# A change to a kernel

A Trainium2 kernel in Tile for eight cores. Each change is traced through the code before it is run; then its result is given, and at the end why.

## The inputs

From the reference program:

~~~python
kernel_name = 'mk_adaln_d1_jaxref_r8_9aa6c8'
~~~

The reference program's inputs, by name, type and shape, before any split over the cores:

~~~text
L0_attn_u: bfloat16 [4, 512, 256]
L0_attn_W_in: bfloat16 [4640, 256]
L0_attn_conv_w: bfloat16 [4352, 1, 4]
L0_attn_conv_b: bfloat16 [4352]
L0_attn_z_bias: bfloat16 [256]
L0_attn_D: bfloat16 [32]
L0_attn_W_out: bfloat16 [256, 256]
L0_ffn_W1: bfloat16 [1024, 256]
L0_ffn_W2: bfloat16 [256, 1024]
L0_ffn_W3: bfloat16 [1024, 256]
L0_c: bfloat16 [4, 256]
L0_wmod: bfloat16 [256, 1536]
~~~

## The kernel

This version passes the check below.

~~~python
import numpy as np
import ml_dtypes
from concourse import mybir
import concourse.bass as bass
from concourse.libnrt import (
    TRN2_NUM_CORES_PER_NODE,
    PhysicalAddress,
    get_dma_mask_from_physical,
    logical_to_physical_core_id,
)
AF = mybir.ActivationFunctionType
ALU = mybir.AluOpType
BF = mybir.dt.bfloat16
F32 = mybir.dt.float32
NODE = TRN2_NUM_CORES_PER_NODE
GROUP = [list(range(8))]
EPS = 1e-5
C_IDENT, C_DM, C_TM, C_END1 = 0, 128, 160, 224
C_U, C_TRI, C_O, C_ONE, C_BLK, C_END2 = 0, 128, 256, 384, 512, 528
def _constants():
    p = np.arange(128)
    k, m = p[:, None], p[None, :]
    same = (k // 64) == (m // 64)
    a = np.zeros((128, C_END1), np.float32)
    a[:, C_IDENT:C_DM] = k == m
    a[:, C_DM:C_TM] = (k % 32) == np.arange(32)[None, :]
    a[:, C_TM:C_END1] = (k % 64) <= np.arange(64)[None, :]
    b = np.zeros((128, C_END2), np.float32)
    b[:, C_U:C_TRI] = same & (k > m)
    b[:, C_TRI:C_O] = same & (k <= m)
    b[:, C_O:C_ONE] = same
    b[:, C_ONE:C_BLK] = 1.0
    b[:, C_BLK:C_END2] = (k // 64) == (np.arange(16)[None, :] // 8)
    h = np.array([[1.0]])
    while h.shape[0] < 128:
        h = np.block([[h, h], [h, -h]])
    h8 = h[:8, :8]
    h8k = np.einsum("ij,dc->dijc", h8, np.eye(32)).reshape(32, 2048)
    return [t.astype(ml_dtypes.bfloat16) for t in (a, b, h, h8k)]
def _ranks(node_id_4):
    phys = [logical_to_physical_core_id(lg, node_id_4, trn_type="TRN2") for lg in range(NODE)]
    return {phys[lg]: (lg, phys) for lg in range(NODE)}
def _spread(mask, start, n):
    es = [e for e in range(16) if mask >> e & 1]
    return sum(1 << es[(start + i) % len(es)] for i in range(n))
def input_shard_spec():
    batch = ("core_a", "core_b")
    every = ("core_a", "core_b", "hbm")
    return {
        "L0_attn_u": (batch, None, None),
        "L0_c": (batch, None),
        "L0_attn_z_bias": ("hbm",),
        "L0_attn_D": ("hbm",),
        "L0_ffn_W1": (every, None),
        "L0_ffn_W3": (every, None),
        "L0_ffn_W2": (every, None),
    }
def kernel(tc, ins, outs):
    ET = mybir.EngineType
    with (
        tc.sbuf_pool(name="sb", bufs=1) as sb,
        tc.psum_pool(name="pa", bufs=2) as pa,
        tc.psum_pool(name="pb", bufs=4) as pb,
        tc.psum_pool(name="pc", bufs=2) as pc,
    ):
        with tc.manual_schedule(engines={ET.PE, ET.Activation, ET.DVE, ET.Pool}):
            _body(tc, ins, outs, sb, pa, pb, pc)
def _body(tc, ins, outs, sb, pa, pb, pc):
    nc = tc.nc
    V, S, G, PE = nc.vector, nc.scalar, nc.gpsimd, nc.tensor
    u = ins["L0_attn_u"]
    W = ins["L0_attn_W_in"]
    k1d, k2d, khd, k8d = [nc.inline_tensor(t, name=f"kc{i}") for i, t in enumerate(_constants())]
    def T(shape, dt, name):
        return sb.tile(shape, dt, name=name)
    def PA():
        return pa.tile([128, 512], F32, name="pa_t", tag="pa_t")
    def PB():
        return pb.tile([128, 512], F32, name="pb_t", tag="pb_t")
    def PC():
        return pc.tile([128, 512], F32, name="pc_t", tag="pc_t")
    def PCb():
        return pc.tile([128, 1024], BF, name="pc_t", tag="pc_t")
    def PBb():
        return pb.tile([128, 1024], BF, name="pb_t", tag="pb_t")
    def PAb():
        return pa.tile([128, 1024], BF, name="pa_t", tag="pa_t")
    K1 = T([128, C_END1], BF, "K1")
    K2 = T([128, C_END2], BF, "K2")
    HAD = T([128, 128], BF, "HAD")
    K8 = T([32, 8, 256], BF, "K8")
    x_t = T([128, 4, 256], BF, "x_t")
    crow = T([2, 128], BF, "crow")
    wm = T([128, 2, 1536], BF, "wm")
    WB = T([128, 8, 256], BF, "WB")
    WC = T([128, 8, 256], BF, "WC")
    Wx = T([128, 256], BF, "Wx")
    Wz = T([128, 256], BF, "Wz")
    WA = T([16, 256], BF, "WA")
    cw = T([17, 512], BF, "cw")
    cb = T([17, 128], BF, "cb")
    zb = T([1, 128], BF, "zb")
    Db = T([128, 16], BF, "Db")
    W1 = T([128, 256], BF, "W1")
    W3 = T([128, 256], BF, "W3")
    W2 = T([32, 1024], BF, "W2")
    WO = T([128, 2, 256], BF, "WO")
    xo = T([128, 2, 256], BF, "xo")
    wmv = ins["L0_wmod"][:, :].rearrange("(k p) n -> p k n", p=128)
    cwd = ins["L0_attn_conv_w"]
    cbd = ins["L0_attn_conv_b"]
    D = nc.sync.dma_start
    E = nc.gpsimd.dma_start
    S.dma_start(out=K1[:], in_=k1d[:, :])
    D(out=x_t[:], in_=u[0].rearrange("(t p) d -> p t d", p=128))
    S.dma_start(out=crow[:], in_=ins["L0_c"][:, :].rearrange("o (k p) -> (o k) p", p=128))
    S.dma_start(out=wm[:, :, 0:512], in_=wmv[:, :, 0:512])
    S.preload_act_table_set("natural_log_exp_and_others")
    hs = nc.sync.partition_id() % 2
    hg = nc.gpsimd.partition_id() % 2
    def wrows(off, n):
        return W[bass.ds(hs * n + off, n), :]
    wbv = W[bass.ds(hs * 1024 + 256, 1024), :].rearrange("(n p) d -> p n d", p=128)
    wcv = W[bass.ds(hs * 1024 + 2304, 1024), :].rearrange("(n p) d -> p n d", p=128)
    D(out=WB[:, 0:4], in_=wbv[:, 0:4])
    D(out=WA[:], in_=wrows(4608, 16))
    D(out=Wx[:], in_=wrows(0, 128))
    D(out=WB[:, 4:8], in_=wbv[:, 4:8])
    def load_cw(src, g, q, h):
        rows = cwd[bass.ds(h * 1024 + 256 + 2048 * src + 512 * g, 512), :, :]
        q(
            out=cw[src * 8 + g * 4:src * 8 + g * 4 + 4, :].rearrange("j (i q) -> j i q", i=4),
            in_=rows.rearrange("(i j r) o k -> j i (r o k)", i=4, j=4),
        )
    E(out=cb[16:17, :], in_=cbd[bass.ds(hg * 128, 128)].rearrange("(a q) -> a q", a=1))
    for src in range(2):
        E(
            out=cb[src * 8:src * 8 + 8, :],
            in_=cbd[bass.ds(hg * 1024 + 256 + 2048 * src, 1024)].rearrange("(t q) -> t q", q=128),
        )
    E(out=cw[16:17, :], in_=cwd[bass.ds(hg * 128, 128), :, :].rearrange("(a r) o k -> a (r o k)", a=1))
    load_cw(0, 0, D, hs)
    load_cw(0, 1, D, hs)
    load_cw(1, 0, D, hs)
    load_cw(1, 1, D, hs)
    D(out=K2[:], in_=k2d[:, :])
    D(out=WC[:], in_=wcv)
    D(out=W1[:], in_=ins["L0_ffn_W1"][:, :])
    D(out=W3[:], in_=ins["L0_ffn_W3"][:, :])
    D(out=W2[:], in_=ins["L0_ffn_W2"][:, :])
    D(out=K8[:].rearrange("p a b -> p (a b)"), in_=k8d[:, :])
    D(out=HAD[:], in_=khd[:, :])
    D(out=Wz[:], in_=wrows(4352, 128))
    E(out=zb[:], in_=ins["L0_attn_z_bias"][:].rearrange("(a q) -> a q", a=1))
    E(out=Db[:], in_=ins["L0_attn_D"][:].partition_broadcast(128))
    D(out=wm[:, :, 512:1536], in_=wmv[:, :, 512:1536])
    D(out=WO[:], in_=ins["L0_attn_W_out"][:, :].rearrange("(k p) c -> p k c", p=128))
    D(
        out=xo[:],
        in_=u[0].rearrange("(q h p) d -> h p q d", q=2, h=2)[bass.ds(hs, 1)].rearrange("h p q d -> p (h q) d"),
    )
    ident = K1[:, C_IDENT:C_DM]
    DM = K1[:, C_DM:C_TM]
    TM = K1[:, C_TM:C_END1]
    Um = K2[:, C_U:C_TRI]
    TRIm = K2[:, C_TRI:C_O]
    OBD = K2[:, C_O:C_ONE]
    ONE = K2[:, C_ONE:C_BLK]
    BLK = K2[:, C_BLK:C_END2]
    P = T([128, 17, 520], BF, "P")
    XC = T([128, 17, 512], BF, "XC")
    og = T([128, 8, 2, 256], BF, "og")
    wrm = T([128, 512], BF, "wrm")
    nhalf = T([128, 4], F32, "nhalf")
    epsb = T([128, 1], F32, "epsb")
    V.memset(wrm[:], 0.0)
    V.memset(epsb[:], EPS)
    G.memset(nhalf[:], -0.5)
    G.memset(P[:, :, 0:3], 0.0)
    V.memset(og[:].rearrange("p r q d -> p (r q d)").bitcast(F32), 0.0)
    def warm(n, alloc):
        w = alloc()
        for _ in range(n):
            PE.matmul(w[:], lhsT=wrm[:, 0:128], rhs=wrm[:], start=True, stop=True)
    warm(9, PC)
    sc = T([128, 2], BF, "sc")
    scb = T([128, 2, 128], BF, "scb")
    modv = T([128, 8], F32, "modv")
    def modvec(half):
        mvp = PC()
        for vi in range(2):
            for dc in range(2):
                col = vi * 2 + dc
                v0 = half * 768 + vi * 256 + dc * 128
                for k in range(2):
                    PE.matmul(
                        mvp[:, col:col + 1], lhsT=wm[:, k, v0:v0 + 128], rhs=sc[:, k:k + 1],
                        start=(k == 0), stop=(k == 1),
                    )
        c0 = half * 4
        V.tensor_copy(modv[:, c0:c0 + 2], mvp[:, 0:2])
        V.tensor_scalar(modv[:, c0 + 2:c0 + 4], in0=mvp[:, 2:4], scalar1=1.0, scalar2=None, op0=ALU.add)
    WTx = T([128, 2, 128], BF, "WTx")
    WTz = T([128, 2, 128], BF, "WTz")
    WTA = T([128, 2, 16], BF, "WTA")
    WTB = T([128, 2, 1024], BF, "WTB")
    WTC = T([128, 2, 1024], BF, "WTC")
    def small_T(dst, src, n, eng="v", alloc=None):
        tp = (alloc or PCb)()
        for k in range(2):
            PE.transpose(tp[:, k * n:k * n + n], src[:n, k * 128:k * 128 + 128], ident[:n, :n])
        o = dst[:].rearrange("p k n -> p (k n)")
        if eng == "v":
            V.tensor_copy(o, tp[:, :2 * n])
        else:
            S.copy(o, tp[:, :2 * n])
    def big_T(dst, src, g, eng, alloc=None):
        for k in range(2):
            tp = (alloc or PCb)()
            for i in range(4):
                PE.transpose(tp[:, i * 128:i * 128 + 128], src[:, g * 4 + i, k * 128:k * 128 + 128], ident)
            o = dst[:, k, g * 512:g * 512 + 512].rearrange("p (j i r) -> p i j r", i=4, j=4)
            s_ = tp[:, 0:512].rearrange("p (i j r) -> p i j r", i=4, j=4)
            if eng[k] == "v":
                V.tensor_copy(o, s_)
            else:
                S.copy(o, s_)
    e1 = T([2, 128], F32, "e1")
    sc2 = T([2, 128], BF, "sc2")
    st1 = T([128, 4, 6], F32, "st1")
    mv1 = T([128, 4, 2], F32, "mv1")
    rs1 = T([128, 4], F32, "rs1")
    xh = T([128, 4, 256], BF, "xh")
    hT = T([128, 2, 512], BF, "hT")
    S.activation(e1[:], crow[:], AF.Exp, scale=-1.0)
    V.bn_stats(st1[:, 0, :], x_t[:, 0, :])
    V.bn_stats(st1[:, 1, :], x_t[:, 1, :])
    V.tensor_scalar(e1[:], in0=e1[:], scalar1=1.0, scalar2=1e18, op0=ALU.add, op1=ALU.min)
    S.activation(e1[:], e1[:], AF.Ln)
    S.activation(e1[:], e1[:], AF.Exp, scale=-1.0)
    V.bn_stats(st1[:, 2, :], x_t[:, 2, :])
    V.bn_stats(st1[:, 3, :], x_t[:, 3, :])
    for t in range(4):
        V.bn_aggr(mv1[:, t, :], st1[:, t, :])
    S.activation(rs1[:], mv1[:, :, 1], AF.Ln, bias=epsb[:])
    S.activation(rs1[:], rs1[:], AF.Exp, scale=-0.5)
    V.tensor_tensor(sc2[:], in0=e1[:], in1=crow[:], op=ALU.mult)
    def xhat(t, eng):
        eng.tensor_scalar(
            xh[:, t, :], in0=x_t[:, t, :], scalar1=mv1[:, t, 0:1], scalar2=rs1[:, t:t + 1],
            op0=ALU.subtract, op1=ALU.mult,
        )
    tp = PCb()
    PE.transpose(tp[:, 0:2], sc2[:], ident[:2, :2])
    xhat(3, G)
    xhat(0, V)
    V.tensor_copy(sc[:], tp[:, 0:2])
    G.tensor_copy(scb[:], sc[:].unsqueeze(2).to_broadcast([128, 2, 128]))
    xhat(1, V)
    xhat(2, V)
    modvec(0)
    big_T(WTB, WB, 0, "sv")
    small_T(WTA, WA, 16)
    small_T(WTx, Wx, 128, "s")
    warm(2, PA)
    htp = [PCb(), PAb()]
    for t in (0, 1, 2, 3):
        for dc in range(2):
            PE.transpose(htp[dc][:, t * 128:t * 128 + 128], xh[:, t, dc * 128:dc * 128 + 128], ident)
    V.tensor_scalar(
        hT[:, 0, :], in0=htp[0][:, 0:512], scalar1=modv[:, 2:3], scalar2=modv[:, 0:1], op0=ALU.mult, op1=ALU.add
    )
    S.activation(hT[:, 1, :], htp[1][:, 0:512], AF.Identity, scale=modv[:, 3:4], bias=modv[:, 1:2])
    cwT = T([128, 4, 18], BF, "cwT")
    cbT = T([128, 17], F32, "cbT")
    dg = T([128, 4, 16, 32], BF, "dg")
    dgx = T([128, 4, 128], BF, "dgx")
    cwp = PCb()
    for k in range(4):
        PE.transpose(cwp[:, k * 18:k * 18 + 17], cw[:].rearrange("g (q k) -> g k q", k=4)[:, k], ident[:17, :17])
    PE.transpose(cwp[:, 80:97], cb[:], ident[:17, :17])
    V.tensor_copy(cwT[:, :, 0:17], cwp[:, 0:72].rearrange("p (k g) -> p k g", k=4)[:, :, 0:17])
    V.tensor_copy(cbT[:], cwp[:, 80:97])
    def diag(gg, eng):
        eng.tensor_tensor(
            dg[:, :, gg * 4:gg * 4 + 4, :],
            in0=DM.unsqueeze(1).unsqueeze(1).to_broadcast([128, 4, 4, 32]),
            in1=cwT[:, :, gg * 4:gg * 4 + 4].unsqueeze(3).to_broadcast([128, 4, 4, 32]), op=ALU.mult,
        )
    diag(0, V)
    share = T([128, 768], BF, "share")
    fw = T([128, 8, 768], BF, "fw")
    hin = T([128, 256], BF, "hin")
    def ffn_weights():
        tp = PBb()
        for wi, w_ in enumerate((W1, W3)):
            for k in range(2):
                PE.transpose(tp[:, (wi * 2 + k) * 128:(wi * 2 + k) * 128 + 128], w_[:, k * 128:k * 128 + 128], ident)
        S.copy(share[:, 0:512], tp[:, 0:512])
        hp = PB()
        for i in range(8):
            PE.matmul(hp[:, 0:256], lhsT=W2[:, i * 128:i * 128 + 128], rhs=K8[:, i, :], start=(i == 0), stop=(i == 7))
        S.copy(hin[:], hp[:, 0:256])
    def ffn_weights2():
        hp = PC()
        PE.matmul(hp[:, 0:256], lhsT=HAD[:], rhs=hin[:], start=True, stop=True)
        S.activation(share[:, 512:768], hp[:, 0:256], AF.Copy, scale=1.0 / 32.0)
    def ffn_share():
        with tc.collective(replica_groups=GROUP, shared_outs=[fw[:]], sems=1) as cc:
            cc.remote_dma_broadcast_einops(fw[:], share[:], remote_sem=cc.sems[0], repeat="R p f -> S p R f")
            cc.wait_inc(cc.sems[0], 16, acquire=[fw[:]])
    DVE_P = ()
    ring = [0]
    def PR():
        ring[0] += 1
        return PA() if ring[0] % 2 else PC()
    def project(slot, lhs):
        ps = PR()
        for k in range(2):
            PE.matmul(ps[:], lhsT=lhs(k), rhs=hT[:, k, :], start=(k == 0), stop=(k == 1))
        if slot in DVE_P:
            V.tensor_copy(P[:, slot, 3:515], ps[:])
        else:
            S.copy(P[:, slot, 3:515], ps[:])
    def project_group(gg, js=range(4)):
        WT, g = (WTB, gg) if gg < 2 else (WTC, gg - 2)
        for j in js:
            c0 = g * 512 + j * 128
            project(gg * 4 + j, lambda k: WT[:, k, c0:c0 + 128])
    def bias_evac(s_, src, eng):
        if eng == "v":
            V.tensor_scalar(XC[:, s_, :], in0=src[:], scalar1=cbT[:, s_:s_ + 1], scalar2=None, op0=ALU.add)
        else:
            S.activation(XC[:, s_, :], src[:], AF.Identity, bias=cbT[:, s_:s_ + 1])
    def conv_group(gg, eng):
        cv = [PB() for _ in range(4)]
        for k in range(4):
            for i in range(4):
                for j in range(4):
                    PE.matmul(
                        cv[i][32 * j:32 * j + 32, :],
                        lhsT=dg[32 * i:32 * i + 32, k, gg * 4 + j, :],
                        rhs=P[32 * i:32 * i + 32, gg * 4 + j, k:k + 512],
                        start=(k == 0), stop=(k == 3),
                    )
        for i in range(4):
            bias_evac(gg * 4 + i, cv[i], eng[i])
    adt = T([128, 4, 16], BF, "adt")
    ap_ = PC()
    for t in range(4):
        for k in range(2):
            PE.matmul(
                ap_[:, t * 16:t * 16 + 16], lhsT=hT[:, k, t * 128:t * 128 + 128], rhs=WTA[:, k, :],
                start=(k == 0), stop=(k == 1),
            )
    t1 = T([128, 64], F32, "t1")
    t2 = T([128, 64], F32, "t2")
    S.activation(t1[:], ap_[:, 0:64], AF.Abs)
    V.tensor_scalar(t2[:], in0=ap_[:, 0:64], scalar1=0.0, scalar2=None, op0=ALU.max)
    S.activation(t1[:], t1[:], AF.Exp, scale=-1.0)
    S.activation(t1[:], t1[:], AF.Ln, bias=1.0)
    V.scalar_tensor_tensor(
        adt[:].rearrange("p t h -> p (t h)"), in0=t1[:], scalar=-1.0, in1=t2[:], op0=ALU.mult, op1=ALU.subtract
    )
    R = T([128, 4, 16, 64], BF, "R")
    def rtile(t, eng):
        eng.tensor_tensor(
            R[:, t], in0=TM.unsqueeze(1).to_broadcast([128, 16, 64]),
            in1=adt[:, t, :].unsqueeze(2).to_broadcast([128, 16, 64]), op=ALU.mult,
        )
    for t in range(4):
        rtile(t, G)
    project_group(0)
    diag(1, V)
    big_T(WTB, WB, 1, "vv")
    diag(2, V)
    V.tensor_tensor(
        dgx[:], in0=ident.unsqueeze(1).to_broadcast([128, 4, 128]),
        in1=cwT[:, :, 16:17].to_broadcast([128, 4, 128]), op=ALU.mult,
    )
    conv_group(0, "vvvv")
    project_group(1)
    project(16, lambda k: WTx[:, k, :])
    L = T([128, 8, 512], BF, "L")
    def lidx(g, e, cpp):
        return g * 4 + cpp * 2 + e
    def decay(cpp, g, e):
        sg = PR()
        PE.matmul(
            sg[:], lhsT=Um,
            rhs=R[:, 2 * cpp:2 * cpp + 2, 8 * g:8 * g + 8, :].rearrange("p c (t e) l -> p e c t l", e=2)[:, e],
            start=True, stop=True,
        )
        li = lidx(g, e, cpp)
        S.activation(L[:, li, :], sg[:], AF.Exp)
        G.tensor_tensor(
            L[:, li, :].rearrange("p (s l) -> p s l", l=64),
            in0=L[:, li, :].rearrange("p (s l) -> p s l", l=64),
            in1=TM.unsqueeze(1).to_broadcast([128, 8, 64]), op=ALU.mult,
        )
    dp = PC()
    for i, m_ in enumerate((Um, TRIm)):
        PE.matmul(dp[:, i * 64:i * 64 + 64], lhsT=m_, rhs=adt[:].rearrange("p t h -> p (t h)"), start=True, stop=True)
    av = adt[:].rearrange("p t (i e) -> p e t i", e=2)
    for e in range(2):
        for par in range(2):
            PE.matmul(
                dp[64 * e:64 * e + 64, 128 + 32 * par:160 + 32 * par],
                lhsT=OBD[:, 64 * par:64 * par + 64], rhs=av[:, e], start=True, stop=True,
            )
    dec = T([128, 2, 4, 16], F32, "dec")
    decH = T([128, 2, 4, 8], F32, "decH")
    S.activation(dec[:].rearrange("p a t h -> p (a t h)"), dp[:, 0:128], AF.Exp)
    S.activation(decH[:].rearrange("p r t i -> p (r t i)"), dp[:, 128:192], AF.Exp)
    gs = T([128, 512], F32, "gs")
    gm = T([128, 512], F32, "gm")
    gab = T([128, 2, 256], BF, "gab")
    W2g = T([128, 8, 8, 32], BF, "W2g")
    WoT = T([128, 2, 256], BF, "WoT")
    def gates():
        gp = PB()
        for vi, v0 in enumerate((512, 1280)):
            for k in range(2):
                PE.matmul(
                    gp[:, vi * 256:vi * 256 + 256], lhsT=scb[:, k, :], rhs=wm[:, k, v0:v0 + 256],
                    start=(k == 0), stop=(k == 1),
                )
        V.tensor_scalar(gs[:], in0=gp[:], scalar1=0.0, scalar2=2.0, op0=ALU.is_ge, op1=ALU.mult)
        S.activation(gm[:], gp[:], AF.Abs)
        V.tensor_scalar(gm[:], in0=gm[:], scalar1=0.25, scalar2=None, op0=ALU.max)
        V.scalar_tensor_tensor(
            gab[:].rearrange("p a d -> p (a d)"), in0=gs[:], scalar=1.0, in1=gm[:], op0=ALU.subtract, op1=ALU.mult
        )
    def wo_t():
        tp = PBb()
        for s_ in range(2):
            for k in range(2):
                PE.transpose(tp[:, s_ * 256 + k * 128:s_ * 256 + k * 128 + 128], WO[:, k, s_ * 128:s_ * 128 + 128], ident)
        V.tensor_tensor(
            WoT[:], in0=tp[:, 0:512].rearrange("p (s d) -> p s d", s=2),
            in1=gab[:, 0:1].to_broadcast([128, 2, 256]), op=ALU.mult,
        )
    def w2gate():
        for i in range(0, 8, 2):
            V.tensor_tensor(
                W2g[:, i:i + 2],
                in0=fw[:, :, 512 + i * 32:512 + i * 32 + 64].rearrange("p r (i d) -> p i r d", i=2),
                in1=gab[:, 1].rearrange("p (r d) -> p r d", r=8).unsqueeze(1).to_broadcast([128, 2, 8, 32]),
                op=ALU.mult,
            )
    xtok = T([128, 4, 16, 8], BF, "xtok")
    xd = T([128, 4, 16, 8], BF, "xd")
    xD = T([128, 4, 16, 8], BF, "xD")
    def conv_x():
        cx = PB()
        for k in range(4):
            PE.matmul(cx[:], lhsT=dgx[:, k, :], rhs=P[:, 16, k:k + 512], start=(k == 0), stop=(k == 3))
        bias_evac(16, cx, "v")
    def x_tok():
        tp = PBb()
        for t in range(4):
            PE.transpose(tp[:, t * 128:t * 128 + 128], XC[:, 16, t * 128:t * 128 + 128], ident)
        V.tensor_copy(xtok[:].rearrange("p t h q -> p (t h q)"), tp[:, 0:512])
        V.tensor_tensor(
            xd[:].rearrange("p t h q -> p (t h) q"), in0=xtok[:].rearrange("p t h q -> p (t h) q"),
            in1=dec[:, 0].rearrange("p t h -> p (t h)").unsqueeze(2).to_broadcast([128, 64, 8]), op=ALU.mult,
        )
    def x_skip():
        G.tensor_tensor(
            xD[:], in0=xtok[:],
            in1=Db[:].unsqueeze(1).unsqueeze(3).to_broadcast([128, 4, 16, 8]), op=ALU.mult,
        )
    decay(0, 0, 0)
    decay(0, 0, 1)
    conv_x()
    gates()
    big_T(WTC, WC, 0, "ss", PBb)
    wo_t()
    x_tok()
    diag(3, V)
    small_T(WTz, Wz, 128, "v", PBb)
    modvec(1)
    decay(1, 0, 0)
    decay(1, 0, 1)
    ffn_weights()
    big_T(WTC, WC, 1, "vs", PBb)
    conv_group(1, "vsvs")
    ffn_weights2()
    decay(0, 1, 0)
    decay(0, 1, 1)
    project_group(2, (0, 1))
    ffn_share()
    x_skip()
    Bt = T([128, 4, 1024], BF, "Bt")
    def btok(t, eng):
        tp = PBb()
        for i in range(8):
            PE.transpose(tp[:, i * 128:i * 128 + 128], XC[:, i, t * 128:t * 128 + 128], ident)
        if eng == "v":
            V.tensor_copy(Bt[:, t, :], tp[:])
        else:
            S.copy(Bt[:, t, :], tp[:])
    btok(0, "v")
    btok(1, "v")
    project_group(2, (2, 3))
    btok(2, "v")
    decay(1, 1, 0)
    decay(1, 1, 1)
    btok(3, "v")
    stb = [PC(), PC()]
    for t in range(4):
        for i in range(8):
            for par in range(2):
                PE.matmul(
                    stb[par][:, t * 128 + i * 16:t * 128 + i * 16 + 16],
                    lhsT=Bt[64 * par:64 * par + 64, t, i * 128:i * 128 + 128],
                    rhs=xd[64 * par:64 * par + 64, t, 2 * i:2 * i + 2, :],
                    start=True, stop=True,
                )
    Sm = T([128, 4, 2, 8, 16], F32, "Sm")
    for par in range(2):
        V.tensor_tensor(
            Sm[:, :, par], in0=stb[par][:].rearrange("p (t i q) -> p t i q", t=4, i=8),
            in1=BLK.unsqueeze(1).unsqueeze(1).to_broadcast([128, 4, 8, 16]), op=ALU.mult,
        )
    Hb = T([128, 8, 128], BF, "Hb")
    Hf = [T([128, 128], F32, f"Hf{c}") for c in range(3)]
    smv = Sm[:].rearrange("p t r i q -> p (t r) (i q)")
    def hstep(c):
        if c == 0:
            G.tensor_copy(Hb[:, 1, :], smv[:, 0])
            return
        prev = smv[:, 0] if c == 1 else Hf[(c - 1) % 3][:]
        cur = Hf[c % 3][:]
        G.tensor_tensor(
            cur.rearrange("p (i q) -> p i q", q=16), in0=prev.rearrange("p (i q) -> p i q", q=16),
            in1=decH[:, c % 2, c // 2, :].unsqueeze(2).to_broadcast([128, 8, 16]), op=ALU.mult,
        )
        G.tensor_tensor(cur, in0=cur, in1=smv[:, c], op=ALU.add)
        G.tensor_copy(Hb[:, c + 1, :], cur)
    MT = T([128, 8, 512], BF, "MT")
    ST = T([128, 2, 512], BF, "ST")
    def scores(cpp, g, alloc, stage=()):
        sp = [alloc(), alloc()]
        for c in range(2):
            for t in range(4):
                i = g * 4 + t
                for par in range(2):
                    tok = (2 * cpp + c) * 128 + par * 64
                    for e in range(2):
                        s0 = (c * 4 + t) * 64
                        PE.matmul(
                            sp[e][64 * par:64 * par + 64, s0:s0 + 64],
                            lhsT=XC[64 * e:64 * e + 64, i, tok:tok + 64],
                            rhs=XC[64 * e:64 * e + 64, 8 + i, tok:tok + 64],
                            start=True, stop=True,
                        )
        for e in range(2):
            li = lidx(g, e, cpp)
            if e in stage:
                S.copy(ST[:, cpp, :], sp[e][:])
                V.tensor_tensor(MT[:, li, :], in0=ST[:, cpp, :], in1=L[:, li, :], op=ALU.mult)
            else:
                V.tensor_tensor(MT[:, li, :], in0=sp[e][:], in1=L[:, li, :], op=ALU.mult)
    y1 = T([128, 4, 16, 8], BF, "y1")
    xy = T([128, 4, 16, 8], BF, "xy")
    def inter(q):
        yi = PA()
        if q == 0:
            V.memset(yi[0:64, 0:128], 0.0)
        for c in range(max(1, 4 * q), 4 * q + 4):
            par, t = c % 2, c // 2 - 2 * q
            for i in range(8):
                PE.matmul(
                    yi[64 * par:64 * par + 64, t * 128 + i * 16:t * 128 + i * 16 + 16],
                    lhsT=XC[:, 8 + i, c * 64:c * 64 + 64], rhs=Hb[:, c, i * 16:i * 16 + 16],
                    start=True, stop=True,
                )
        ts = slice(2 * q, 2 * q + 2)
        V.tensor_tensor(
            y1[:, ts].rearrange("p t h q -> p (t h) q"), in0=yi[:, 0:256].rearrange("p (a q) -> p a q", q=8),
            in1=dec[:, 1, ts].rearrange("p t h -> p (t h)").unsqueeze(2).to_broadcast([128, 32, 8]), op=ALU.mult,
        )
        V.tensor_tensor(xy[:, ts], in0=y1[:, ts], in1=xD[:, ts], op=ALU.add)
    y3 = T([128, 4, 128], BF, "y3")
    yT = T([128, 512], BF, "yT")
    def outy(q, alloc):
        yy = [alloc(), alloc()]
        for par in range(2):
            q0 = 64 * par
            PE.matmul(
                yy[par][q0:q0 + 64, 0:256], lhsT=ident[q0:q0 + 64, q0:q0 + 64],
                rhs=xy[q0:q0 + 64, 2 * q:2 * q + 2].rearrange("p t h q -> p (t h q)"),
                start=True, stop=False, skip_group_check=True,
            )
        for t in range(2):
            for h in range(16):
                for par in range(2):
                    q0 = 64 * par
                    li = lidx(h // 8, h % 2, q)
                    s0 = (t * 4 + (h % 8) // 2) * 64
                    PE.matmul(
                        yy[par][q0:q0 + 64, t * 128 + h * 8:t * 128 + h * 8 + 8],
                        lhsT=MT[q0:q0 + 64, li, s0:s0 + 64], rhs=xtok[q0:q0 + 64, 2 * q + t, h, :],
                        start=False, stop=(t == 1 and h == 15), skip_group_check=True,
                    )
        for par in range(2):
            q0 = 64 * par
            V.tensor_tensor(
                y3[q0:q0 + 64, 2 * q:2 * q + 2].rearrange("p t q -> p (t q)"), in0=yy[par][q0:q0 + 64, 0:256],
                in1=gate[q0:q0 + 64, 2 * q:2 * q + 2].rearrange("p t q -> p (t q)"), op=ALU.mult,
            )
    def ytrans(q):
        tp = PAb()
        for t in range(2):
            PE.transpose(tp[:, t * 128:t * 128 + 128], y3[:, 2 * q + t, :], ident)
        S.copy(yT[:, 256 * q:256 * q + 256], tp[:, 0:256])
    yr = [T([128, 2, 128], BF, f"yr{q}") for q in range(2)]
    def exchange(q):
        with tc.collective(replica_groups=GROUP, shared_outs=[yr[q][:]], sems=1, alternate_barrier_sems=True) as cc:
            for arm in tc.SwitchCoreId([mybir.EngineType.Pool], n=4 * NODE):
                lg, phys = _ranks(arm.node_id_4 & 1)[arm.pa.phys]
                me = lg % 2
                for dst_lg in (lg ^ 1, lg):
                    pa_ = PhysicalAddress.from_phys(phys[dst_lg])
                    t0 = 256 * q + (dst_lg % 2) * 128
                    cc.remote_dma(
                        yr[q][:, me, :], yT[:, t0:t0 + 128], remote_sem=cc.sems[0],
                        pid=pa_.pnc, routing_id=pa_.rid,
                        dma_engine_mask=_spread(get_dma_mask_from_physical(arm.pa.phys, phys[dst_lg]), 8 * (dst_lg % 2), 8),
                    )
            cc.wait_inc(cc.sems[0], 16, acquire=[yr[q][:]])
    x2 = T([128, 2, 256], F32, "x2")
    xh2 = T([128, 2, 256], BF, "xh2")
    h2 = T([128, 2, 2, 128], BF, "h2")
    hid = T([128, 2, 8, 128], BF, "hid")
    sgt = T([128, 2, 2, 512], BF, "sgt")
    x3 = T([128, 2, 256], BF, "x3")
    def oproj(q):
        op_ = PA()
        for s_ in range(2):
            PE.matmul(op_[:, 0:256], lhsT=yr[q][:, s_, :], rhs=WoT[:, s_, :], start=(s_ == 0), stop=(s_ == 1))
        V.tensor_tensor(x2[:, q, :], in0=op_[:, 0:256], in1=xo[:, q, :], op=ALU.add)
        st = T([128, 6], F32, f"l2st{q}")
        mv = T([128, 2], F32, f"l2mv{q}")
        rs = T([128, 1], F32, f"l2rs{q}")
        V.bn_stats(st[:], x2[:, q, :])
        V.bn_aggr(mv[:], st[:])
        V.tensor_scalar(rs[:], in0=mv[:, 1:2], scalar1=EPS, scalar2=None, op0=ALU.add)
        G.tensor_tensor(rs[:], in0=rs[:], in1=nhalf[:, 0:1], op=ALU.pow)
        V.tensor_scalar(
            xh2[:, q, :], in0=x2[:, q, :], scalar1=mv[:, 0:1], scalar2=rs[:], op0=ALU.subtract, op1=ALU.mult
        )
    def h2t(q):
        tp = PCb()
        for dc in range(2):
            PE.transpose(tp[:, dc * 128:dc * 128 + 128], xh2[:, q, dc * 128:dc * 128 + 128], ident)
        for dc in range(2):
            V.tensor_scalar(
                h2[:, q, dc, :], in0=tp[:, dc * 128:dc * 128 + 128], scalar1=modv[:, 6 + dc:7 + dc],
                scalar2=modv[:, 4 + dc:5 + dc], op0=ALU.mult, op1=ALU.add,
            )
    def ffn1(q):
        for r in range(2):
            pg, pl = PB(), PB()
            for w_, dst in ((0, pg), (1, pl)):
                for i in range(4):
                    for k in range(2):
                        c0 = (w_ * 2 + k) * 128
                        PE.matmul(
                            dst[:, i * 128:i * 128 + 128], lhsT=fw[:, r * 4 + i, c0:c0 + 128], rhs=h2[:, q, k, :],
                            start=(k == 0), stop=(k == 1),
                        )
            S.activation(sgt[:, q, r, :], pg[:], AF.Silu)
            V.tensor_tensor(
                hid[:, q, 4 * r:4 * r + 4, :].rearrange("p a n -> p (a n)"), in0=sgt[:, q, r, :], in1=pl[:], op=ALU.mult
            )
    def ffn2(q):
        fo = PC()
        for i in range(8):
            PE.matmul(
                fo[:, 0:256], lhsT=hid[:, q, i, :], rhs=W2g[:, i].rearrange("p r d -> p (r d)"),
                start=(i == 0), stop=(i == 7),
            )
        V.tensor_tensor(x3[:, q, :], in0=fo[:, 0:256], in1=x2[:, q, :], op=ALU.add)
    ov = outs[0][:, :, :].rearrange("b (q h p) d -> q h p b d", q=2, h=2)
    def gather(q):
        with tc.collective(replica_groups=GROUP, shared_outs=[og[:, :, q, :]], sems=1, alternate_barrier_sems=True) as cc:
            for arm in tc.SwitchCoreId([mybir.EngineType.Pool], n=4 * NODE):
                lg, phys = _ranks(arm.node_id_4 & 1)[arm.pa.phys]
                r = lg % 8
                dst = phys[lg - r]
                pa_ = PhysicalAddress.from_phys(dst)
                cc.remote_dma(
                    og[:, (r % 2) * 4 + r // 2, q, :], x3[:, q, :], remote_sem=cc.sems[0],
                    pid=pa_.pnc, routing_id=pa_.rid,
                    dma_engine_mask=_spread(get_dma_mask_from_physical(arm.pa.phys, dst), 2 * r, 2),
                )
                if r == 0:
                    cc.wait_inc(cc.sems[0], 16, acquire=[og[:, :, q, :]])
        for h in range(2):
            D(out=ov[q, h], in_=og[:, 4 * h:4 * h + 4, q, :])
    for c in range(7):
        hstep(c)
    zp = PA()
    PE.matmul(zp[:], lhsT=ONE[0:1, :], rhs=zb[:].unsqueeze(1).to_broadcast([1, 4, 128]), start=True, stop=False, skip_group_check=True)
    for t in range(4):
        for k in range(2):
            PE.matmul(
                zp[:, t * 128:t * 128 + 128], lhsT=hT[:, k, t * 128:t * 128 + 128], rhs=WTz[:, k, :],
                start=False, stop=(t == 3 and k == 1), skip_group_check=True,
            )
    gate = T([128, 4, 128], BF, "gate")
    S.preload_act_table_set("silu_and_others")
    S.activation(gate[:].rearrange("p t q -> p (t q)"), zp[:], AF.Silu)
    conv_group(2, "vsvs")
    w2gate()
    project_group(3, (0, 1, 2))
    scores(0, 0, PB, (1,))
    project_group(3, (3,))
    scores(1, 0, PB, (1,))
    conv_group(3, "svsv")
    scores(0, 1, PC, (1,))
    inter(0)
    scores(1, 1, PB, (1,))
    outy(0, PC)
    inter(1)
    ytrans(0)
    exchange(0)
    outy(1, PC)
    oproj(0)
    ytrans(1)
    exchange(1)
    h2t(0)
    ffn1(0)
    oproj(1)
    ffn2(0)
    h2t(1)
    gather(0)
    ffn1(1)
    ffn2(1)
    gather(1)
~~~

## The check

Each version is built for the chip and then run in the instruction-level simulator with its race detector on. The run must end, and the outputs must be finite and agree with the reference within bounds. A version can fail by a data race, a semaphore race, a deadlock, NaN or inf, wrong values, a read of memory that it has not written, or a refusal by the build. The simulator fills memory that was never written with NaN and refuses most reads of bytes that still belong to an earlier tile. Tile gives a tile its slot at its first write; tiles of one tag take their slots in the order in which the code first writes them, while other ready work may be reordered; a deadlock over slots is found when the kernel is built.

## Change 1, to the kernel above

~~~diff
--- before.py
+++ after.py
@@ -178,8 +178,8 @@
     G.memset(nhalf[:], -0.5)
     G.memset(P[:, :, 0:3], 0.0)
     V.memset(og[:].rearrange("p r q d -> p (r q d)").bitcast(F32), 0.0)
-    def warm(n, alloc):
-        w = alloc()
+    def warm(n, alloc, tile_=None):
+        w = tile_ or alloc()
         for _ in range(n):
             PE.matmul(w[:], lhsT=wrm[:, 0:128], rhs=wrm[:], start=True, stop=True)
     warm(9, PC)
@@ -484,7 +484,7 @@
     decay(1, 0, 1)
     ffn_weights()
     big_T(WTC, WC, 1, "vs", PBb)
-    conv_group(1, "vsvs")
+    conv_group(1, "vvvs")
     ffn_weights2()
     decay(0, 1, 0)
     decay(0, 1, 1)
@@ -565,9 +565,9 @@
     y1 = T([128, 4, 16, 8], BF, "y1")
     xy = T([128, 4, 16, 8], BF, "xy")
     def inter(q):
-        yi = PA()
+        yi = PB()
         if q == 0:
-            V.memset(yi[0:64, 0:128], 0.0)
+            PE.matmul(yi[0:64, 0:128], lhsT=wrm[:, 0:64], rhs=wrm[:, 0:128], start=True, stop=True)
         for c in range(max(1, 4 * q), 4 * q + 4):
             par, t = c % 2, c // 2 - 2 * q
             for i in range(8):
@@ -584,34 +584,39 @@
         V.tensor_tensor(xy[:, ts], in0=y1[:, ts], in1=xD[:, ts], op=ALU.add)
     y3 = T([128, 4, 128], BF, "y3")
     yT = T([128, 512], BF, "yT")
-    def outy(q, alloc):
-        yy = [alloc(), alloc()]
+    ybank = [None, None]
+    def outy_mm(q, par, t, h, start):
+        q0 = 64 * par
+        li = lidx(h // 8, h % 2, q)
+        s0 = (t * 4 + (h % 8) // 2) * 64
+        PE.matmul(
+            ybank[q][par][q0:q0 + 64, t * 128 + h * 8:t * 128 + h * 8 + 8],
+            lhsT=MT[q0:q0 + 64, li, s0:s0 + 64], rhs=xtok[q0:q0 + 64, 2 * q + t, h, :],
+            start=start, stop=False, skip_group_check=True,
+        )
+    def outy_a(q, alloc):
+        ybank[q] = [alloc(), alloc()]
+        for t in range(2):
+            for h in range(8):
+                for par in range(2):
+                    outy_mm(q, par, t, h, t == 0 and h == 0)
+    def outy_b(q):
         for par in range(2):
             q0 = 64 * par
+            for t in range(2):
+                for h in range(8, 16):
+                    outy_mm(q, par, t, h, False)
             PE.matmul(
-                yy[par][q0:q0 + 64, 0:256], lhsT=ident[q0:q0 + 64, q0:q0 + 64],
+                ybank[q][par][q0:q0 + 64, 0:256], lhsT=ident[q0:q0 + 64, q0:q0 + 64],
                 rhs=xy[q0:q0 + 64, 2 * q:2 * q + 2].rearrange("p t h q -> p (t h q)"),
-                start=True, stop=False, skip_group_check=True,
-            )
-        for t in range(2):
-            for h in range(16):
-                for par in range(2):
-                    q0 = 64 * par
-                    li = lidx(h // 8, h % 2, q)
-                    s0 = (t * 4 + (h % 8) // 2) * 64
-                    PE.matmul(
-                        yy[par][q0:q0 + 64, t * 128 + h * 8:t * 128 + h * 8 + 8],
-                        lhsT=MT[q0:q0 + 64, li, s0:s0 + 64], rhs=xtok[q0:q0 + 64, 2 * q + t, h, :],
-                        start=False, stop=(t == 1 and h == 15), skip_group_check=True,
-                    )
-        for par in range(2):
-            q0 = 64 * par
+                start=False, stop=True, skip_group_check=True,
+            )
             V.tensor_tensor(
-                y3[q0:q0 + 64, 2 * q:2 * q + 2].rearrange("p t q -> p (t q)"), in0=yy[par][q0:q0 + 64, 0:256],
+                y3[q0:q0 + 64, 2 * q:2 * q + 2].rearrange("p t q -> p (t q)"), in0=ybank[q][par][q0:q0 + 64, 0:256],
                 in1=gate[q0:q0 + 64, 2 * q:2 * q + 2].rearrange("p t q -> p (t q)"), op=ALU.mult,
             )
     def ytrans(q):
-        tp = PAb()
+        tp = PBb()
         for t in range(2):
             PE.transpose(tp[:, t * 128:t * 128 + 128], y3[:, 2 * q + t, :], ident)
         S.copy(yT[:, 256 * q:256 * q + 256], tp[:, 0:256])
@@ -636,8 +641,9 @@
     hid = T([128, 2, 8, 128], BF, "hid")
     sgt = T([128, 2, 2, 512], BF, "sgt")
     x3 = T([128, 2, 256], BF, "x3")
-    def oproj(q):
+    def oproj(q, n):
         op_ = PA()
+        warm(n, None, op_)
         for s_ in range(2):
             PE.matmul(op_[:, 0:256], lhsT=yr[q][:, s_, :], rhs=WoT[:, s_, :], start=(s_ == 0), stop=(s_ == 1))
         V.tensor_tensor(x2[:, q, :], in0=op_[:, 0:256], in1=xo[:, q, :], op=ALU.add)
@@ -651,8 +657,9 @@
         V.tensor_scalar(
             xh2[:, q, :], in0=x2[:, q, :], scalar1=mv[:, 0:1], scalar2=rs[:], op0=ALU.subtract, op1=ALU.mult
         )
-    def h2t(q):
+    def h2t(q, n):
         tp = PCb()
+        warm(n, PC)
         for dc in range(2):
             PE.transpose(tp[:, dc * 128:dc * 128 + 128], xh2[:, q, dc * 128:dc * 128 + 128], ident)
         for dc in range(2):
@@ -660,9 +667,10 @@
                 h2[:, q, dc, :], in0=tp[:, dc * 128:dc * 128 + 128], scalar1=modv[:, 6 + dc:7 + dc],
                 scalar2=modv[:, 4 + dc:5 + dc], op0=ALU.mult, op1=ALU.add,
             )
-    def ffn1(q):
-        for r in range(2):
+    def ffn1(q, rs, n=0):
+        for r in rs:
             pg, pl = PB(), PB()
+            warm(n, None, pg)
             for w_, dst in ((0, pg), (1, pl)):
                 for i in range(4):
                     for k in range(2):
@@ -720,23 +728,26 @@
     project_group(3, (3,))
     scores(1, 0, PB, (1,))
     conv_group(3, "svsv")
-    scores(0, 1, PC, (1,))
+    outy_a(0, PC)
+    outy_a(1, PA)
+    scores(0, 1, PB, (1,))
     inter(0)
+    inter(1)
     scores(1, 1, PB, (1,))
-    outy(0, PC)
-    inter(1)
+    outy_b(0)
     ytrans(0)
     exchange(0)
-    outy(1, PC)
-    oproj(0)
+    outy_b(1)
     ytrans(1)
+    oproj(0, 2)
     exchange(1)
-    h2t(0)
-    ffn1(0)
-    oproj(1)
+    h2t(0, 2)
+    ffn1(0, (0,))
+    oproj(1, 0)
+    ffn1(0, (1,))
+    h2t(1, 0)
+    ffn1(1, (0, 1))
     ffn2(0)
-    h2t(1)
     gather(0)
-    ffn1(1)
     ffn2(1)
     gather(1)
~~~

### Trace

1. The hunks in order.
 - `warm` gains `tile_`, so it can write a given tile.
 - `conv_group(1, ...)` becomes "vvvs": XC slot 5 is evacuated by DVE instead of ScalarE.
 - `inter` takes `yi` from `pb_t` instead of `pa_t`; its DVE memset becomes a matmul on `wrm`.
 - `outy` splits into `outy_a` (h 0..7) and `outy_b` (h 8..15, identity add of `xy`, gate multiply); banks are kept in `ybank`.
 - `ytrans` moves to `pb_t`.
 - `oproj`, `h2t`, `ffn1` gain a `warm` call (`ffn1` with n=0 in every call here, so no matmul); `ffn1` takes a list of r.
 - The tail is reordered: `outy_a(0, PC)`, `outy_a(1, PA)`, `scores(0,1)` on PB, both `inter`, then `outy_b`, and so on.

2. `warm`: `w = tile_ or alloc()`. With `oproj(0, 2)` the tile is `op_`, and two full-bank matmuls write 0 to `op_[:]` before the `start=True` matmul on columns 0:256. Both are PE instructions, and matmuls complete in program order. `wrm` is zeroed by `V.memset(wrm[:], 0.0)` and nothing else writes it.
 With `alloc` None, could `None()` be called? Only if a tile object were false. The printed code gives a tile no false value, and an ordinary Python object is true. In `warm(0, PC)` from `h2t(1, 0)` a tile is requested and never written; a slot comes at first write, so it takes none. What the builder does with an unused tile beyond that is not printed.

3. `conv_group(1, "vvvs")`: `bias_evac` on DVE writes `XC[:, 5, :]` with `cbT[:, 5:6]`, the same formula as the Identity activation with bias. `cbT` is written much earlier on DVE. Closed.

4. `inter(0)`: the matmul has lhsT `wrm[:, 0:64]` (K=128, M=64), rhs `wrm[:, 0:128]`, output `yi[0:64, 0:128]`: shapes agree. Are these zeros lost when later matmuls carry `start=True` in the same bank?
 For c=1 the output is partitions 64:128, columns 0:128. For c=2, par 0, t=1, it is partitions 0:64, columns 128:256. The second clears bits over quadrants 0 and 1 of the bank, but the Trainium skill's PSUM page says only bits are cleared, not data. Nothing accumulates into columns 0:128 of partitions 0:64 afterwards, so zeros remain. c=3 fills partitions 64:128, columns 128:256. The DVE read of `yi[:, 0:256]` meets written data everywhere. For q=1, c=4..7 fills all four blocks.
 All these matmuls have K=128, so no two row tiles meet in a bank.

5. `outy_a(0)`: who wrote its operands? h=0..7 gives `lidx(0, h%2, 0)` = 0 or 1, written by `scores(0, 0)`. For q=1 the values are 2 and 3, written by `scores(1, 0)`. Both calls precede `outy_a`. `xtok` comes from `x_tok()`. The last trip, t=1, h=7: s0 = (4+3)*64 = 448, ending at 512, in range.

6. Accumulation bits. For par 0 the first matmul (t=0, h=0) has `start=True` and output `[0:64, 0:8]`. Could the other columns add to stale data, since they use `start=False`?
 The PSUM page states that `first_mm` clears the whole 2 KiB bank over the written quadrants. So h=1 writes columns 8:16 with bits clear: overwrite and set. t=1, h=0 writes 128:136 likewise. Par 1 writes partitions 64:128 in its own tile, a different bank, with its own start at h=0. M=64 covers whole quadrants, so no rounding reaches other rows.
 In `outy_b` h=8..15 covers columns 64:128 and 192:256, still clear: overwrite. The identity matmul then finds all 256 columns set and adds `xy`. The sum equals the earlier one up to order. It carries `stop=True` over the region DVE reads.

7. Could another `first_mm` clear these bits between `outy_a` and `outy_b`? Both `pc_t` slots hold `ybank[0]`, both `pa_t` slots hold `ybank[1]`. Between them come `scores` on PB, `inter` on PB, `ytrans` on PBb. Two live tiles never share a bank. Closed.

8. Slot cycles. Holding all of PA and PC is the risk. `outy_a(0)` needs the two PC slots: previous users are `project_group(3)` tiles and `stb`, all with readers earlier on ACT or DVE. `outy_a(1)` needs PA: `zp` is read by the gate activation, projections by `S.copy`.
 The next PC write is `warm(2, PC)` in `h2t(0)`, after `outy_b(0)`; the next PA write is `oproj(0)`, after `outy_b(1)`. Neither sits before its release.
 PB: conv_group(3) fills four slots, evacuated "svsv". Then `scores(0,1)` takes two, `inter(0)` one, `inter(1)` one: four. `scores(1,1)` waits for the `scores(0,1)` readers, a DVE multiply and an ACT copy already queued. `outy_b` takes no new bank. `ytrans(0)` waits for the `yi` or scores reads, queued on DVE or ACT before. No cycle.

9. In `h2t(0, 2)` the call `tp = PCb()` precedes warm's `PC()`, but warm writes first. Would this invert slots? A slot is given at first write; warm's tile takes one and has no reader, `tp` takes the next. Two slots suffice.

10. Early `inter(1)`: it reads `Hb[:, 4..7]`, from hsteps 3..6, queued on Pool before any exchange; C slots 8..15 of XC come from conv_group(2) and (3), both earlier. `y1`, `xy` slices 2:4 are separate from 0:2; `xD` and `dec` are old. `outy_b(0)` reads li 4 and 5, from `scores(0,1)`; `outy_b(1)` reads 6 and 7, from `scores(1,1)`. All precede.

11. `ytrans(1)` now may run while exchange(0) is in flight. It writes `yT[:, 256:512]`; exchange(0) sends t0 = 0 or 128, 128 columns. Bytes are disjoint. The Pool order is exchange(0), `pow` of oproj(0), exchange(1), `pow` of oproj(1), gather(0), gather(1). The `pow` waits for PE, which waits for `yr[0]`; on PE `ytrans(1)` stands before `oproj(0)` and needs only DVE's y3, not Pool. Collective order is the same on every core, so alternating barriers see the same sequence.

12. FFN tail. `ffn1(0, (0,))` writes `hid[:, 0, 0:4]`, `ffn1(0, (1,))` writes 4:8; `ffn2(0)` follows both. `h2t(1)` follows `oproj(1)`; `ffn1(1, (0, 1))` follows `h2t(1)`. `gather(0)` follows `ffn2(0)`, `gather(1)` follows `ffn2(1)`. On DVE, the `xh2` scaling of oproj(1) waits for Pool, which waits only for exchange(1) and earlier work on DVE. The parameter `rs` of `ffn1` and the local `rs` of `oproj` are separate scopes.

13. Bank conflicts: `op_`, `pg` and `yi` are now PE-written and then DVE- or ACT-read inside one tile, ordered by Tile's same-bank tracking. par 0 and par 1 in `outy_b` are different banks, so DVE reading par 0 while PE writes par 1 does not collide.

14. Weighing: no step ended in a fault. The riskiest access is the `start=False` write into untouched columns of `ybank`, closed by `t == 0 and h == 0` starting each bank once, with the whole-bank clear. The residual doubt is the unused tile of `warm(0, PC)` and the object truth test. The forecast is that the version passes.

Verdict before the run: it passes the check (chance of passing: 83 in 100).

### Result

The version passed the check.

## Why change 1 passed

A near version deadlocked:

~~~text
concourse.bass_interp.DeadlockException: Deadlock detected!
Tile pa_t_1301 (needed by I-1302, InstMatmult from kernel.py::621) is waiting for a slot of tag 'pa_t' (without tag= or offset=, a tile's tag is its name) of pool 'pa' (bufs=2); all of that tag's slots are held by pa_t_1094, pa_t_1095.
If the tiles on a line above must be live at the same time, raise bufs= for their tag or give some of them another tag.
Core 0, ins I-1303, InstMatmult from kernel.py::621 deadlocked waiting for instruction I-1302, InstMatmult from kernel.py::621 to start in instruction I-1303
[cut]
~~~

From that version to this one:

~~~diff
--- before.py
+++ after.py
@@ -617,5 +617,5 @@
             )
     def ytrans(q):
-        tp = PAb()
+        tp = PBb()
         for t in range(2):
             PE.transpose(tp[:, t * 128:t * 128 + 128], y3[:, 2 * q + t, :], ident)
~~~

The easiest place to break was the slots of `pa_t`. `outy_a(1, PA)` writes both `ybank[1]` tiles early, and `tc.psum_pool(name="pa", bufs=2)` has only two slots. They come free after the two DVE multiplies in `outy_b(1)`. Before that, the tail runs `outy_b(0)` and then `ytrans(0)`. In this version `ytrans` says `tp = PBb()`, so its transposes take a `pb_t` slot whose earlier reader is already queued. The next `pa_t` write is in `oproj(0, 2)`, after `outy_b(1)`.

The near version had `tp = PAb()`. Its message says that `pa_t_1301`, needed by I-1302, waits for `pa_t` while `pa_t_1094` and `pa_t_1095` hold both slots; these two carry successive numbers, and `ybank[1]` is the only pair of `pa_t` tiles that the code requests back to back. The hunk puts `PE.transpose` of `ytrans` at line 621, the line the message names, so I-1302, which follows tile 1301 directly, is the first transpose of `ytrans(0)`. PE is in `tc.manual_schedule`, so `outy_b(1)` stands behind that transpose and could not free the slots. The rule, from the message and the stated slot rule: a tile needs a free slot at its first write, and one whose slot is released only after work that stands behind it in the same queue never gets it.

Values hold because each bank gets one start, `t == 0 and h == 0`; by the Trainium skill's PSUM page this clears the whole bank's bits over the written quadrants, so later columns overwrite and `xy` adds.

The trace in hindsight. The forecast was right. Step 8 decided it: both `pa_t` slots stay with `ybank[1]` until `outy_b(1)`, and `oproj(0)` is the next writer of that tag. Its count of four `pb_t` tiles, two for `scores(0,1)` and one for each `inter`, also recounts. Steps 5 and 6 recount: s0 reaches 448, and h 8 to 15 fills columns 64:128 and 192:256.



Step 2 rested on how the builder treats an unwritten tile and on a tile's truth value; the pass settles both for this build. A chip run is not run.

To carry over. When a change opens accumulation tiles early so that they fill every slot of a tag, check each later first write of that tag up to the release, in the order of the manually scheduled queue, and give any that falls between them another tag.
